# A change to a kernel

A Trainium2 kernel in Tile. Each change is traced through the code before it is run; then its result is given, and at the end why.

## The inputs

The reference program's inputs, by name, type and shape:

~~~text
x: float32 [8, 512, 256]
itok_B_0_7: int32 [8]
condB_tauraws: float32 [8]
cond_256: float32 [8, 64]
condB_bn2: float32 [8]
cond_1024: float32 [8, 256]
L0_cond_weight: float32 [8, 256, 256]
L0_cond_bias: float32 [8, 256]
L0_attn_Wq: float32 [256, 256]
L0_attn_Wk: float32 [256, 256]
L0_attn_Wv: float32 [256, 256]
L0_attn_Wo: float32 [256, 256]
L0_attn_G1: float32 [256, 16]
L0_attn_G2: float32 [16, 256]
L0_attn_gamma: float32 [256]
L0_attn_beta: float32 [256]
L0_attn_theta: float32 [16, 1, 16]
L0_cond2_tau_ctx: float32 []
L0_cond2_Wg: float32 [256, 512]
L0_cond2_bg: float32 [256]
L0_cond2_Wn1: float32 [64, 256]
L0_cond2_bn1: float32 [64]
L0_cond2_Wsoma: float32 [256, 256]
L0_cond2_bsoma: float32 [256]
L0_cond2_Wtemp: float32 [256, 256]
L0_cond2_btemp: float32 [256]
L0_cond2_Wout: float32 [256, 256]
L0_cond2_gamma: float32 [256]
L0_cond2_beta: float32 [256]
L0_ffn_w_gate: float32 [1024, 256]
L0_ffn_w_up: float32 [1024, 256]
L0_ffn_w_down: float32 [256, 1024]
~~~

## The kernel

This version passes the check below. Parts that the changes do not touch are left out, as marked.

~~~python
import heapq
import math
from contextlib import ExitStack
import concourse.bass as bass
import concourse.tile as tile
from concourse import mybir
from concourse.masks import make_identity
from concourse._compat import with_exitstack
F32 = mybir.dt.float32
BF = mybir.dt.bfloat16
I32 = mybir.dt.int32
AF = mybir.ActivationFunctionType
ALU = mybir.AluOpType
AX = mybir.AxisListType
P = 128
EPS = 1e-5
MAGIC = 12582912.0
CH = 32
TWO_PI_1 = 6.28125
TWO_PI_2 = 0.001934051513671875
TWO_PI_3 = 1.2556659146e-06
INV_TWO_PI = 0.15915494309189535
HALF_PI = 1.5707963267948966
PI_BELOW = 3.1415925
class Job:
    def __init__(self, engine, rank, made, cost, late):
        self.engine, self.rank, self.made, self.cost, self.late = engine, rank, made, cost, late
        self.waits, self.then, self.done, self.start = 0, [], False, None
class Plan:
    MATMULS = {"ptr": 0.069, "po": 0.028, "pg": 0.125, "pgt": 0.26, "pm": 0.26}
    TABLES = {AF.Gelu: 1, AF.Silu: 2, AF.Exp: 3, AF.Ln: 4, AF.Sin: 5}
    HOP = 0.09
    def __init__(self):
        self.now = 0.0
        self.count = 0
        self.events = []
        self.rank = (0, 0)
        self.queue = []
        self.ready = {e: [] for e in ("vector", "scalar", "gpsimd", "sync")}
        self.busy = dict.fromkeys(("tensor", "vector", "scalar", "gpsimd", "sync"), False)
        self.order = {e: [] for e in self.busy}
        self.uses = {}
        self.pitch = {}
        self.before = {}
        self.table = 0
        self.port = {"vector": 0.0, "gpsimd": 0.0}
        self.tiling = None
        self.idle_from = self.warm = self.transfers = 0.0
    def span(self, ap):
        (row, rows), *rest = ap.ap
        pitch = self.pitch.get(ap.name, row)
        part, lo = divmod(ap.offset, pitch)
        return part, part + row // pitch * (rows - 1) + 1, lo, lo + sum(abs(step) * (n - 1) for step, n in rest) + 1
    def pending(self, ap, reads=False):
        p, q, lo, hi = self.span(ap)
        uses = self.uses[ap.name] = [u for u in self.uses.get(ap.name, ()) if not u[1].done]
        return [
            job for (a, b, c, d), job, write in uses if (write or reads) and a < q and p < b and c < hi and lo < d
        ]
    def left(self, tile):
        return all(u[1].done for u in self.uses.get(tile.name, ()))
    def follow(self, new, old):
        self.before[new.name] = [u[1] for u in self.uses.get(old.name, ()) if not u[1].done]
    def add(self, engine, op, args, kw, made):
        on_chip = lambda v: isinstance(v, bass.AP) and v.space != bass.MemoryType.DRAM
        outs = [v for v in (args[0] if args else kw["out"], kw.get("accum_out")) if isinstance(v, bass.AP)]
# ... lines 67 to 86 left out
        needs = {j for v in ins for j in self.pending(v)}
# ... lines 88 to 132 left out
        done = end + job.late
# ... lines 134 to 142 left out
        self.now, kind, _, what = heapq.heappop(self.events)
# ... lines 144 to 149 left out
        what.done = True
# ... lines 151 to 180 left out
    def keep(self, tc):
        info = mybir.DependencyInfo(mybir.DependencyClass.NoSync, mybir.DependencyReason.SCHED_ONLY)
        for engine in ("tensor", "vector", "scalar", "gpsimd"):
            for before, after in zip(self.order[engine], self.order[engine][1:]):
                tc.add_manual_dep(after.ins, before.ins.name, info, reason="order of issue")
class Engine:
    def __init__(self, plan, name, engine):
        self.plan, self.name, self.engine = plan, name, engine
    def __getattr__(self, op):
        issue = getattr(self.engine, op)
        def planned(*args, **kw):
            made = issue(*args, **kw)
            if op != "value_load":
                self.plan.add(self.name, op, args, kw, made)
            return made
        return planned
class Pool:
    def __init__(self, plan, pool, bufs):
        self.plan, self.pool, self.bufs, self.last = plan, pool, bufs, {}
    def tile(self, shape, dtype, tag=None, name=None):
        made = self.pool.tile(shape, dtype, tag=tag or name, name=name)
        self.plan.pitch[made.name] = math.prod(shape[1:])
        last = self.last.setdefault(tag or name, [])
        if len(last) == self.bufs:
            old = next((t for t in last if t.space == bass.MemoryType.PSUM and self.plan.left(t)), last[0])
            last.remove(old)
            self.plan.follow(made, old)
        last.append(made)
        return made
    def free(self, tag):
        last = self.last.get(tag, ())
        return self.bufs - len(last) + sum(self.plan.left(t) for t in last)
@with_exitstack
def adaln_attn_ffn_kernel(ctx: ExitStack, tc: tile.TileContext, a: dict, out: bass.AP):
    nc = tc.nc
    x = a["x"]
    B, T, C = x.shape
    NT = T // P
    KC = C // P
    NS = a["weightT"].shape[0]
    H, HD = 16, 16
    NG = 4
    D = a["blend"].shape[0]
    HN = a["wn1T"].shape[1]
    INNER = a["w_gateT"].shape[1]
    KI = INNER // P
    plan = Plan()
    engines = {n: Engine(plan, n, getattr(nc, n)) for n in ("tensor", "vector", "scalar", "gpsimd", "sync")}
    te, ve, ac, gp, sy = engines.values()
    def pool(name, bufs, **kw):
        return Pool(plan, ctx.enter_context(tc.tile_pool(name=name, bufs=bufs, **kw)), bufs)
    cp = pool("const", 1)
    ps = pool("ps", 4, space=bass.MemoryType.PSUM)
    ps_t = pool("ps_t", 1, space=bass.MemoryType.PSUM)
    p1, p2, p3, p4, p6 = (pool(f"p{n}", n) for n in (1, 2, 3, 4, 6))
    def bank(name, dtype=F32):
        return ps.tile([P, 512 if dtype == F32 else 1024], dtype, tag="ps", name=name)
    def four_banks(name):
        return ps_t.tile([P, 4, 512], F32, tag="ptr", name=name)
    def written(*aps):
        return not any(plan.pending(v) for v in aps)
    def needs(*aps, banks=1, four=False, when=lambda: True):
        return lambda: when() and written(*aps) and (ps_t.free("ptr") if four else ps.free("ps") >= banks)
    def paced(*aps):
        return lambda: written(*aps) and not plan.ready["vector"]
    ident = cp.tile([P, P], F32, name="ident")
    make_identity(nc, ident)
    ones = cp.tile([P, P], F32, name="ones")
    ve.memset(ones, 1.0)
    minus_half = cp.tile([P, 1], F32, name="minus_half")
    ve.memset(minus_half, -0.5)
    minus_magic = cp.tile([P, 1], F32, name="minus_magic")
    ve.memset(minus_magic, -MAGIC)
    causal = cp.tile([P, 64], F32, name="causal")
    for r in range(2):
        gp.affine_select(
            out=causal[64 * r : 64 * (r + 1), :],
            in_=ones[64 * r : 64 * (r + 1), :64],
            pattern=[[1, 64]],
# ... lines 260 to 264 left out
    own = cp.tile([P, 2, 2, HD], F32, name="own")
# ... lines 266 to 268 left out
    sid_t = cp.tile([1, B], I32, name="sid_t")
    sy.dma_start(sid_t, a["sid"].rearrange("(o n) -> o n", o=1))
    def load_input(b):
        xs = p4.tile([P, NT, C], F32, tag="x", name=f"x_{b}")
        sy.dma_start(xs, x[b].rearrange("(t p) c -> p t c", p=P))
        sid = sy.value_load(sid_t[0:1, b : b + 1], min_val=0, max_val=NS - 1)
        wt = p1.tile([P, KC, C], F32, tag="wt", name=f"wt_{b}")
        sy.dma_start(
            wt,
            a["weightT"].rearrange("s (k p) o -> s p k o", p=P)[bass.ds(sid, 1)].rearrange("s p k o -> (s p) k o"),
        )
        bt = p2.tile([P, KC], F32, tag="bt", name=f"bt_{b}")
        sy.dma_start(bt, a["biasT"][bass.ds(sid, 1)].rearrange("s p k -> (s p) k"))
        return xs, wt, bt
    first_input = load_input(0)
    def load_w(name, src, eng=None):
        rows, cols = src.shape
        t = cp.tile([P, rows // P, cols], F32, name=name)
        (eng or sy).dma_start(t, src.rearrange("(k p) n -> p k n", p=P))
        return t
    def load_row(name, src):
        t = cp.tile([P, src.shape[0]], F32, name=name)
        sy.dma_start(t, src.partition_broadcast(P))
        return t
    theta_c = cp.tile([P, NG], F32, name="theta_c")
    ac.dma_start(theta_c, a["theta_c"])
    wkv = cp.tile([P, KC, 2, C], F32, name="wkv")
# ... lines 296 to 298 left out
    wo = load_w("wo", a["wo"])
    g1 = cp.tile([P, KC, 32], F32, name="g1")
    ve.memset(g1, 0.0)
    sy.dma_start(g1[:, :, :HD], a["g1"].rearrange("(k p) n -> p k n", p=P))
    g2 = cp.tile([64, C], F32, name="g2")
# ... lines 304 to 306 left out
    gamma_a = load_row("gamma_a", a["gamma_a"])
    beta_a = load_row("beta_a", a["beta_a"])
    w = {}
    tau = p1.tile([P, D + 1], F32, tag="tau", name="tau")
    sy.dma_start(tau, a["taus"].partition_broadcast(P))
    blend = p1.tile([D, C], F32, tag="ends", name="blend")
    sy.dma_start(blend, a["blend"])
    raws = {}
    def load_raw(n, *places):
        rows, cols = a[n].shape
        half = rows // P // 2
        raws[n] = [
            place.tile([P, half * cols], F32, tag=tag, name=f"{n}_raw_{s}") for s, (place, tag) in enumerate(places)
        ]
        for s, raw in enumerate(raws[n]):
            sy.dma_start(
                raw.rearrange("p (k n) -> p k n", k=half), a[n].rearrange("(s k p) n -> s p k n", p=P, s=2)[s]
            )
# ... lines 325 to 328 left out
    w["wn2"] = cp.tile([P, D], F32, name="wn2")
    w["bn1"] = cp.tile([P, 1], F32, name="bn1")
# ... lines 331 to 334 left out
    for n in ("bsoma", "btemp"):
        w[n] = cp.tile([P, KC], F32, name=n)
# ... lines 337 to 341 left out
    for n in ("gamma_c", "beta_c"):
        w[n] = load_row(n, a[n])
    def chunk(t):
        return slice(t * P, (t + 1) * P)
    diag = p1.tile([P, NG, P], F32, tag="tgate", name="diag")
# ... lines 347 to 350 left out
    posn = p1.tile([P, NT], F32, tag="posn", name="posn")
    gp.iota(posn, pattern=[[P, NT]], base=0, channel_multiplier=1, allow_small_or_imprecise_dtypes=True)
    half_pi = cp.tile([P, 1], F32, name="half_pi")
    ve.memset(half_pi, HALF_PI)
    ang = p1.tile([P, NT, H * HD], F32, tag="og", name="ang")
    turns = p1.tile([P, NT, H * HD], F32, tag="x2T", name="turns")
    cs = cp.tile([P, NT, NG * P], F32, name="cs")
    cs_by_head = cs.rearrange("p t (h d e) -> p (t h) d e", e=2, d=HD)
    for tp in range(NT // 2):
# ... lines 360 to 368 left out
        angle, turn = ang[:, two].rearrange("p t m -> p (t m)"), turns[:, two].rearrange("p t m -> p (t m)")
        ve.tensor_scalar(turn, angle, INV_TWO_PI, MAGIC, ALU.mult, ALU.add)
        ve.tensor_scalar(turn, turn, -MAGIC, None, ALU.add)
        for part in (TWO_PI_1, TWO_PI_2, TWO_PI_3):
# ... lines 373 to 375 left out
        heads = slice(2 * tp * H, (2 * tp + 2) * H)
# ... lines 377 to 380 left out
    csT = cp.tile([P, NG, T], F32, name="csT")
    def turned_table():
        for g in range(NG):
            pt = bank(f"pcs_{g}")
            for t in range(NT):
                te.transpose(pt[:, t * P : (t + 1) * P], cs[:, t, g * P : (g + 1) * P], ident)
            ac.copy(csT[:, g, :], pt)
    vz_bufs = []
    for i in range(3):
        vz = cp.tile([P, 2, H // 2, 4, HD], F32, name=f"vz{i}")
        gp.memset(vz, 0.0)
        vz_bufs.append(vz)
    def layer_stats(src, mv_row):
        st = p3.tile([P, nc.vector.BN_STATS_DIM], F32, tag="bn", name="bn")
        ve.bn_stats(st, src)
        ve.bn_aggr(mv_row, st)
    def layer_rstd(mv, name):
        r = p2.tile([P, 2], F32, tag="rstd", name=name)
        gp.tensor_scalar(r, mv[:, :, 1], 4.0 * EPS, None, ALU.add)
        gp.tensor_tensor(r, r, minus_half.to_broadcast([P, 2]), ALU.pow)
        return r
    def attention(b, xs, wt, bt):
        x2s[b] = xs
        xT = p1.tile([P, KC, T], F32, tag="xT", name=f"xT_{b}")
        for k in range(KC):
            pt = bank(f"pxT_{b}_{k}")
            for t in range(NT):
                te.transpose(pt[:, chunk(t)], xs[:, t, chunk(k)], ident)
            ac.copy(xT[:, k, :], pt)
        yield needs(xT, wt, banks=2)
        yT = p1.tile([P, KC, T], F32, tag="yT", name=f"yT_{b}")
        for o in range(KC):
            py = bank(f"py_{b}_{o}")
            for k in range(KC):
                te.matmul(py, wt[:, k, chunk(o)], xT[:, k, :], start=k == 0, stop=k == KC - 1)
            ac.activation(yT[:, o, :], py, AF.Identity, bias=bt[:, o : o + 1])
        wt_free[0] = b + 1
        yield needs(yT, banks=2)
        kTs, qTs, vzs, toks = {}, {}, {}, {}
        def project(t):
            tp, u = divmod(t, 2)
            pkv = bank(f"pkv_{b}_{t}")
            for k in range(KC):
                te.matmul(
                    pkv, yT[:, k, chunk(t)], wkv[:, k].rearrange("p e c -> p (e c)"), start=k == 0, stop=k == KC - 1
                )
            sg = p2.tile([P, H, HD], F32, tag="sg", name=f"sg_{b}_{t}")
            ac.activation(sg.rearrange("p h d -> p (h d)"), pkv[:, :C], AF.Silu)
            if u == 0:
                vzs[tp] = vz_bufs[(b * (NT // 2) + tp) % len(vz_bufs)]
                kTs[tp] = p2.tile([P, NG, 2 * P], F32, tag="kT", name=f"kT_{b}_{tp}")
            ac.copy(vzs[tp][:, u, :, 0:4:3, :], pkv[:, C:].rearrange("p (a e d) -> p a e d", e=2, d=HD))
            toks[t] = tok = p3.tile([P, NG * P], F32, tag="tok", name=f"ktok_{b}_{t}")
            gp.tensor_mul(
                tok.rearrange("p (h d e) -> p h d e", e=2, d=HD),
                sg.unsqueeze(3).to_broadcast([P, H, HD, 2]),
                cs[:, t, :].rearrange("p (h d e) -> p h d e", e=2, d=HD),
            )
        sqT = p1.tile([P, KC, T], F32, tag="xT", name=f"sqT_{b}")
        def queries(o):
            pq = bank(f"pq_{b}_{o}")
            for k in range(KC):
                te.matmul(pq, wq[:, k, chunk(o)], yT[:, k, :], start=k == 0, stop=k == KC - 1)
            ac.activation(sqT[:, o, :], pq, AF.Silu)
        def doubled(tp):
            half = slice(2 * P * tp, 2 * P * (tp + 1))
            qTs[tp] = qT = p2.tile([P, NG, 2 * P], F32, tag="qT", name=f"qT_{b}_{tp}")
            for e in range(2):
                for s in range(2):
                    sy.dma_start(qT[e::2, s::2, :], sqT[64 * s : 64 * (s + 1), :, half])
            gp.tensor_mul(qT, qT, csT[:, :, half])
        total = [None]
        sts = {}
        def turn(t):
            tp, u = divmod(t, 2)
            pt = bank(f"pkT_{b}_{t}")
            for g in range(NG):
                te.transpose(pt[:, chunk(g)], toks[t][:, chunk(g)], ident)
            ac.copy(kTs[tp][:, :, chunk(u)], pt.rearrange("p (g n) -> p g n", n=P))
        def states(t, tok):
            tp, u = divmod(t, 2)
            pst = [bank(f"pst_{b}_{t}_{r}")[:, :P].rearrange("p (g f) -> p g f", g=NG) for r in range(2)]
            for g in range(NG):
                for r, hh in ((0, 0), (1, 1), (0, 1), (1, 0)):
                    rows = slice(64 * r, 64 * (r + 1))
                    cols = slice(P * g + 64 * hh, P * g + 64 * (hh + 1))
                    te.matmul(
                        pst[r][64 * hh : 64 * (hh + 1), g, :],
                        tok[rows, cols],
                        vzs[tp][rows, u, 2 * g + hh, 0:4:3, :],
                        start=True,
                        stop=True,
                    )
            for r in range(2):
                c = 2 * t + r
                if c:
                    sts[c] = p6.tile([P, NG, 2, 2 * HD], F32, tag="st", name=f"st_{b}_{c}")
                    gp.tensor_mul(
                        sts[c],
                        total[0].rearrange("p (g f) -> p g f", g=NG).unsqueeze(2).to_broadcast([P, NG, 2, 2 * HD]),
                        own.rearrange("p h e d -> p h (e d)").unsqueeze(1).to_broadcast([P, NG, 2, 2 * HD]),
                    )
                if c == 2 * NT - 1:
                    break
                new = p3.tile([P, P], F32, tag="total", name=f"total_{b}_{c}")
                src = pst[r].rearrange("p g f -> p (g f)")
                if c:
                    ve.tensor_add(new, src, total[0])
                else:
                    ve.tensor_copy(new, src)
                total[0] = new
        ets, aTs = {}, {}
        def energies(tp, hh):
            kT, qT = kTs[tp], qTs[tp]
            pes = [bank(f"pe_{b}_{tp}_{2 * hh + e}").rearrange("p (g u n) -> p g u n", g=NG, u=2) for e in range(2)]
            for g in range(NG):
                for u in range(2):
                    for e, r in ((0, 0), (1, 1), (0, 1), (1, 0)):
                        rows = slice(32 * (2 * hh + e), 32 * (2 * hh + e + 1))
                        at = slice(P * u + 64 * r, P * u + 64 * (r + 1))
                        te.matmul(
                            pes[e][64 * r : 64 * (r + 1), g, u, :], kT[rows, g, at], qT[rows, g, at], start=True, stop=True
                        )
            for e in range(2):
                et = p4.tile([P, NG, 2, 64], F32, tag="et", name=f"et_{b}_{tp}_{2 * hh + e}")
                ve.tensor_mul(
                    et.rearrange("p g u n -> p (g u) n"),
                    pes[e].rearrange("p g u n -> p (g u) n"),
                    causal.unsqueeze(1).to_broadcast([P, 2 * NG, 64]),
                )
                ets[tp, hh, e] = et
        def output(tp):
            qT, vz = qTs[tp], vzs[tp]
            po = [bank(f"po_{b}_{tp}_{r}")[:, :256].rearrange("p (h u n) -> p h u n", h=2, u=2) for r in range(2)]
            begun = set()
            def out(half, pair, u, r, *factors, last):
                q = 32 * pair
                te.matmul(po[r][q : q + 32, half, u, :], *factors, start=(r, q) not in begun, stop=last)
                begun.add((r, q))
            for u in range(2):
                for r in range(2):
                    c = 4 * tp + 2 * u + r
                    if c:
                        at = slice(P * u + 64 * r, P * u + 64 * (r + 1))
                        for half in range(2):
                            for pair in range(4):
                                g, hh = 2 * half + pair // 2, pair % 2
                                out(half, pair, u, r, sts[c][:, g, hh, :], qT[:, g, at], last=False)
            for half in range(2):
                for u in range(2):
                    for e in range(2):
                        for turn in range(2):
                            for pair in range(4):
                                g, hh, r = 2 * half + pair // 2, pair % 2, (pair + turn) % 2
                                rows = slice(64 * r, 64 * (r + 1))
                                out(
                                    half,
                                    pair,
                                    u,
                                    r,
                                    vz[rows, u, 2 * g + hh, 2 * e : 2 * e + 2, :].rearrange("p e d -> p (e d)"),
                                    ets[tp, hh, e][rows, g, u, :],
                                    last=half == 1 and u == 1 and e == 1,
                                )
            aTs[tp] = p2.tile([P, 2, 2 * P], F32, tag="aT", name=f"aT_{b}_{tp}")
            for r in range(2):
                ac.copy(aTs[tp].rearrange("p h (u r n) -> p h u r n", u=2, r=2)[:, :, :, r, :], po[r])
        def turned(t):
            yield needs(toks[t])
            turn(t)
            yield needs(toks[t], vzs[t // 2], banks=2)
            states(t, toks[t])
        project(0)
        yield needs(yT)
        queries(0)
        yield needs(yT)
        queries(1)
        if b == 0:
            yield needs(cs, banks=4)
            turned_table()
        doubled(0)
        yield needs(yT)
        project(1)
        yield from turned(0)
        yield needs(yT)
        project(2)
        yield needs(when=lambda: tail[b - 1])
        doubled(1)
        yield from turned(1)
        yield needs(kTs[0], qTs[0], banks=2)
        energies(0, 0)
        yield needs(yT)
        project(3)
        yield from turned(2)
        yield needs(kTs[0], qTs[0], banks=2)
        energies(0, 1)
        yield needs(ets[0, 1, 0], ets[0, 1, 1], sts[3], banks=2, when=lambda: done[b - 1, "attention"])
        output(0)
        gp.tensor_add(xs, xs, beta_a.unsqueeze(1).to_broadcast([P, NT, C]))
        yield from turned(3)
        yield needs(yT)
        pg = bank(f"pg_{b}")[:64, : T // 2]
        for tp in range(NT // 2):
            for k in range(KC):
                for u in range(2):
                    te.matmul(
                        pg[32 * u : 32 * (u + 1), chunk(tp)],
                        g1[:, k, :],
                        yT[:, k, chunk(2 * tp + u)],
                        start=k == 0,
                        stop=k == KC - 1,
                    )
        g1T = p1.tile([64, T // 2], F32, tag="g1T", name=f"g1T_{b}")
        ac.copy(g1T, pg)
        head[b] = True
        yield needs(kTs[1], qTs[1], banks=2)
        energies(1, 0)
        yield needs(g1T, banks=2)
        pgts = [bank(f"pgt_{b}_{r}").rearrange("p (u c) -> p u c", u=2) for r in range(2)]
        for tp in range(NT // 2):
            for u in range(2):
                rows = slice(32 * u, 32 * (u + 1))
                te.matmul(pgts[u][:, tp, :], g1T[rows, chunk(tp)], g2[rows, :], start=True, stop=True)
        gates = []
        for r in range(2):
            gate = p2.tile([P, 2, C], F32, tag="gate", name=f"gate_{b}_{r}")
            ac.activation(gate, pgts[r], AF.Tanh, scale=0.5)
            gates.append(gate)
        yield needs(kTs[1], qTs[1], banks=2)
        energies(1, 1)
        og = p1.tile([P, NT, C], F32, tag="og", name=f"og_{b}")
        for tp in range(NT // 2):
            t = 2 * tp
            if tp == 1:
                yield needs(ets[1, 1, 0], ets[1, 1, 1], sts[7], banks=2)
                output(1)
                tail[b] = True
            yield needs(aTs[tp])
            pw = bank(f"pw_{b}_{t}").rearrange("p (t c) -> p t c", t=2)
            for u in range(2):
                for k in range(KC):
                    te.matmul(
                        pw[:, u, :], aTs[tp][:, k, chunk(u)], wo[:, k, :], start=k == 0, stop=k == KC - 1
                    )
            mv = p2.tile([P, 2, 2], F32, tag="mv", name=f"mv_{b}_{t}")
            for u in range(2):
                ve.scalar_tensor_tensor(
                    og[:, t + u, :], gates[u][:, tp, :], 1.0, pw[:, u, :], ALU.add, ALU.mult
                )
                layer_stats(og[:, t + u, :], mv[:, u, :])
            rstd = layer_rstd(mv, f"rstd_a{b}_{t}")
            for u in range(2):
                ve.scalar_tensor_tensor(
                    og[:, t + u, :], og[:, t + u, :], mv[:, u, 0:1], gamma_a, ALU.subtract, ALU.mult
                )
                ve.scalar_tensor_tensor(
                    xs[:, t + u, :], og[:, t + u, :], rstd[:, u : u + 1], xs[:, t + u, :], ALU.mult, ALU.add
                )
            normed[b] = tp + 1
    def setup_cond2():
        ids = p1.tile([P, 1], I32, tag="ids", name="ids")
        gp.iota(ids, pattern=[[0, 1]], base=0, channel_multiplier=1)
        def of_ids(mask, scale, offset, name):
            part = p1.tile([P, 1], I32, tag="part", name=f"part_{name}")
            ve.tensor_scalar(part, ids, mask, None, ALU.bitwise_and)
            v = p1.tile([P, 1], F32, tag=name, name=name)
            ve.tensor_scalar(v, part, scale, offset, ALU.mult, ALU.add)
            return v
        place = of_ids(CH - 1, 1.0, 0.0, "place")
        left = of_ids(CH - 1, -1.0, float(CH - 1), "left")
        lag = p1.tile([P, CH], F32, tag="lag", name="lag")
        gp.iota(lag, pattern=[[1, CH]], base=0, channel_multiplier=0, allow_small_or_imprecise_dtypes=True)
        ve.tensor_scalar(lag, lag, place, None, ALU.subtract)
        within = p1.tile([P, CH], F32, tag="within", name="within")
        ve.tensor_scalar(within, lag, 0.0, None, ALU.is_ge)
# ... lines 656 to 662 left out
        own_trace = p1.tile([P, D], F32, tag="own_trace", name="own_trace")
        gp.iota(own_trace, pattern=[[1, D]], base=0, channel_multiplier=0, allow_small_or_imprecise_dtypes=True)
        ve.tensor_scalar(own_trace, own_trace, trace, None, ALU.is_equal)
        posn = p1.tile([P, T], F32, tag="tgate", name="posn")
# ... lines 667 to 674 left out
        behind = p1.tile([P, T], F32, tag="cq", name="behind")
# ... lines 676 to 678 left out
        w["tail"] = cp.tile([P, 4, D], F32, name="tail")
# ... lines 680 to 683 left out
        w["bw_c"] = cp.tile([P, KC, D], F32, name="bw_c")
        bw = w["bw_c"]
        red = p1.tile([P, KC], F32, tag="red", name="red")
# ... lines 687 to 689 left out
        nsp = cp.tile([P, D + 1], F32, name="nsp")
# ... lines 691 to 696 left out
        nsp_r = p1.tile([P, 1], F32, tag="nsp_r", name="nsp_r")
        ve.tensor_reduce(nsp_r, own_trace, AX.X, ALU.add)
        tails = p1.tile([P, D], F32, tag="tails", name="tails")
# ... lines 700 to 702 left out
        w["alpha"] = cp.tile([P, 1], F32, name="alpha")
        ac.activation(w["alpha"], nsp[:, D : D + 1], AF.Exp)
        ac.activation(tails, tails, AF.Exp)
        w["reach"] = cp.tile([P, T], F32, name="reach")
        ac.activation(w["reach"], posn, AF.Exp, scale=nsp_r)
        w["decay"] = cp.tile([P, D, CH], F32, name="decay")
# ... lines 709 to 712 left out
            gp.tensor_copy(w["tail"][rows, r, :], tails[rows, :])
# ... lines 714 to 719 left out
        many = p1.tile([P, KC, P // D, D], F32, tag="ends", name="many")
        ve.tensor_copy(many, bw.unsqueeze(2).to_broadcast([P, KC, P // D, D]))
        w["bw_r"] = cp.tile([P, C], F32, name="bw_r")
# ... lines 723 to 728 left out
        means = p1.tile([P, KC], F32, tag="means", name="means")
# ... lines 730 to 733 left out
    def setup_ffn():
        w["wstep"] = cp.tile([P, 3], F32, name="wstep")
        for i, n in enumerate(("w_gateT", "w_upT", "w_downT")):
# ... lines 737 to 739 left out
            sums = p2.tile([P, 2], F32, tag="sums", name=f"sums_{i}")
# ... lines 741 to 748 left out
            inv = p2.tile([P, 1], F32, tag="winv", name=f"winv_{i}")
            ve.reciprocal(inv, mean)
            q = cp.tile([P, rows // P, cols], BF, name=n)
# ... lines 752 to 759 left out
    def cond2(b, part, parts):
        n = NT // parts
        tiles = range(part * n, (part + 1) * n)
        x2 = x2s[b]
        if part == 0:
            own2[b] = dict(
                xT=p1.tile([P, KC * T], F32, tag="x2T", name=f"x2T_{b}"),
                cT=p1.tile([P, KC * T], F32, tag="cT", name=f"cT_{b}"),
            )
        o2 = own2[b]
        def mine(name):
            return o2[name][:, part * KC * n * P : (part + 1) * KC * n * P].rearrange("p (k n) -> p k n", k=KC)
        def made(name, pool, shape, dtype=F32, tag=None):
            if part == 0:
                o2[name] = pool.tile(shape, dtype, tag=tag or name, name=f"{name}_{b}")
            return o2[name]
        def at(t):
            return chunk(t - tiles[0])
        xT, cT = mine("xT"), mine("cT")
        for k in range(KC):
            pt = bank(f"px2T_{b}_{part}_{k}")[:, : n * P]
            for t in tiles:
                te.transpose(pt[:, at(t)], x2[:, t, chunk(k)], ident)
            ac.copy(xT[:, k, :], pt)
            before = o2["cT"][:, (k + 1) * n * P - 1 : (k + 1) * n * P] if part else 0.0
            ve.tensor_tensor_scan(
                cT[:, k, :], w["alpha"].to_broadcast([P, n * P]), xT[:, k, :], before, ALU.mult, ALU.add
            )
        scanned[b] = part + 1
        yield needs(xT)
        ph = bank(f"ph_{b}_{part}")[:, : n * P // 2]
        for k in range(KC):
            for s in range(2):
                te.matmul(
                    ph[HN * s : HN * (s + 1), :],
                    w["wn1T"][:, k, :],
                    xT[:, k, s * (n * P // 2) : (s + 1) * (n * P // 2)],
                    start=k == 0,
                    stop=k == KC - 1,
                )
        h1 = p1.tile([P, T // 2], F32, tag="h1", name=f"h1_{b}_{part}")[:, : n * P // 2]
        ac.activation(h1, ph, AF.Gelu, bias=w["bn1"])
        yield needs(xT)
        made("soma", p2, [P, KC * T])
        soma = mine("soma")
        for o in range(KC):
            pso = bank(f"pso_{b}_{part}_{o}")[:, : n * P]
            for k in range(KC):
                te.matmul(pso, w["wsomaT"][:, k, chunk(o)], xT[:, k, :], start=k == 0, stop=k == KC - 1)
            ac.activation(soma[:, o, :], pso, AF.Gelu, bias=w["bsoma"][:, o : o + 1])
            yield needs(xT) if o + 1 < KC else needs(h1, banks=2, when=lambda: blended[b - 1])
        mod = made("mod", p2, [P, NT, D])[:, tiles[0] : tiles[0] + n]
        pms = [
            bank(f"pm_{b}_{part}_{s}")[:, : n // 2 * D].rearrange("p (t d) -> p t d", d=D) for s in range(2)
        ]
        for t in range(n // 2):
            for s in range(2):
                rows = slice(HN * s, HN * (s + 1))
                te.matmul(pms[s][:, t, :], h1[rows, chunk(t)], w["wn2"][rows, :], start=True, stop=True)
        for s in range(2):
            ve.tensor_add(
                mod[:, s * (n // 2) : (s + 1) * (n // 2), :],
                pms[s],
                w["bn2"].unsqueeze(1).to_broadcast([P, n // 2, D]),
            )
        ac.activation(mod, mod, AF.Tanh, scale=0.5)
        ve.tensor_scalar(mod, mod, 0.5, 1.0, ALU.mult, ALU.add)
        modt = made("modt", p1, [P, NT, 4, D])[:, tiles[0] : tiles[0] + n]
        gp.tensor_mul(
            modt, mod.unsqueeze(2).to_broadcast([P, n, 4, D]), w["tail"].unsqueeze(1).to_broadcast([P, n, 4, D])
        )
        dms = []
        for d in range(0, D, 4):
            dm = made(f"dm{d}", p2, [P, NT, 4, CH], tag="dm")[:, tiles[0] : tiles[0] + n]
            gp.tensor_mul(
                dm,
                w["decay"][:, d : d + 4].unsqueeze(1).to_broadcast([P, n, 4, CH]),
                mod[:, :, d : d + 4].unsqueeze(3).to_broadcast([P, n, 4, CH]),
            )
            dms.append(dm)
# ... lines 840 to 869 left out
        rows = slice(32 * tiles[0], 32 * (tiles[-1] + 1))
        ve.tensor_mul(ends[rows, :], pc[rows, :], w["bw_r"][rows, :])
        yield needs(ends, banks=2, when=lambda: ended[b] == part and done[b - 1, "cond2"])
        made("tempT", p1, [P, KC * T], tag="c2")
        tempT = mine("tempT")
        rows = slice(0, 32 * (tiles[-1] + 1))
# ... lines 876 to 885 left out
        ended[b] = part + 1
# ... lines 887 to 911 left out
        for o in range(KC):
# ... lines 913 to 922 left out
            gate = p1.tile([P, T], F32, tag="tgate", name=f"tgate_{b}_{part}_{o}")[:, : n * P]
            ac.activation(gate, pgt, AF.Tanh, bias=w["btemp"][:, o : o + 1], scale=0.5)
            ve.scalar_tensor_tensor(soma[:, o, :], gate, 1.0, soma[:, o, :], ALU.add, ALU.mult)
        yield needs(soma, when=lambda: begun[b - 1, "ffn"])
# ... lines 927 to 932 left out
        for t in tiles[::2]:
# ... lines 934 to 937 left out
            squares = p2.tile([P, 2], F32, tag="squares", name=f"squares_{b}_{t}")
# ... lines 939 to 945 left out
            rstd = p2.tile([P, 2], F32, tag="rstd_c", name=f"rstd_{b}_{t}")
# ... lines 947 to 968 left out
    def act_scales(amax, shape, name):
        ve.tensor_scalar(amax, amax, 1e-5, 1.0 / 127.0, ALU.max, ALU.mult)
        inv = p2.tile(shape, F32, tag="inv" + name[0], name=name)
        ve.reciprocal(inv, amax)
        return inv
    def ffn(b):
# ... lines 975 to 977 left out
        def inner(t):
            h = p2.tile([P, INNER], F32, tag="h", name=f"h_{b}_{t}")
# ... lines 980 to 993 left out
            hmax = p2.tile([P, 1], F32, tag="hmax", name=f"hmax_{b}_{t}")
            ve.tensor_reduce(hmax, h, AX.X, ALU.max, apply_absolute_value=True)
            hinv = act_scales(hmax, [P, 1], f"h_inv_{b}_{t}")
            hstep = p2.tile([P, 1], F32, tag="hstep", name=f"hstep_{b}_{t}")
            ve.tensor_scalar(hstep, hmax, w["wstep"][:, 2:3], None, ALU.mult)
            ve.tensor_scalar(h, h, hinv, MAGIC, ALU.mult, ALU.add)
            hq = p2.tile([P, INNER], BF, tag="hq", name=f"hq_{b}_{t}")
            ac.activation(hq, h, AF.Identity, bias=minus_magic)
            hqT = p2.tile([P, KI, P], BF, tag="hqT", name=f"hqT_{b}_{t}")
# ... lines 1003 to 1005 left out
        for t in range(NT):
# ... lines 1007 to 1009 left out
            yield needs(hqT)
            pd = bank(f"pd_{b}_{t}")[:, :C]
            for k in range(KI):
                te.matmul(pd, hqT[:, k, :], w["w_downT"][:, k, :], start=k == 0, stop=k == KI - 1)
            res = p2.tile([P, C], F32, tag="res", name=f"res_{b}_{t}")
            ve.scalar_tensor_tensor(res, pd, hstep, x2[:, t, :], ALU.mult, ALU.add)
            sy.dma_start(out[b, chunk(t), :], res)
    x2s, cqs, own2 = {}, {}, {}
    passed, blended, normed = {-1: True}, {-1: True}, dict.fromkeys(range(B), 0)
    for b in range(B):
        passed[b] = blended[b] = False
    scanned, ended, quantized = dict.fromkeys(range(B), 0), dict.fromkeys(range(B), 0), dict.fromkeys(range(B), 0)
    loaded = {0: first_input}
    wt_free = [0]
    head, tail, begun, done = {}, {}, {}, {}
    for b in range(-1, B):
        head[b] = tail[b] = b < 0
        for what in ("attention", "cond2", "ffn"):
            begun[b, what] = done[b, what] = b < 0
    done[0, "setup_cond2"] = done[0, "setup_ffn"] = False
    running = {}
    following = {"load": 1, "attention": 0, "cond2": 0, "ffn": 0}
    def start(rank, b, what, parts, ready):
        running[rank] = [ready, b, what, parts]
    def first(b, part, parts):
        x2 = x2s[b][:, part * NT // parts : (part + 1) * NT // parts]
        return needs(x2, banks=2, when=lambda: scanned[b] == part and normed[b] * parts > 2 * part)
    start((4, 0), 0, "setup_cond2", setup_cond2(), paced(blend, tau))
    start((4, 1), 0, "setup_ffn", setup_ffn(), paced())
    while True:
        b = following["load"]
        if b < B and wt_free[0] >= b and (b < 3 or done[max(b - 4, 0), "ffn"]):
            plan.rank = (3, b)
            loaded[b] = load_input(b)
            following["load"] += 1
        b = following["attention"]
        if b < B and b in loaded and head[b - 1]:
            start((3, b), b, "attention", attention(b, *loaded[b]), needs(loaded[b][0], banks=2))
            following["attention"] += 1
        b = following["cond2"]
        if b < B and normed[b] >= (2 if b + 1 < B else 1) and passed[b - 1] and done[0, "setup_cond2"] and done[0, "setup_ffn"]:
            parts = 1 if b + 1 < B else 2
            for part in range(parts):
                start((2, b, part), b, ("cond2", part), cond2(b, part, parts), first(b, part, parts))
            following["cond2"] += 1
        b = following["ffn"]
        if b < B and quantized[b] and done[b - 1, "ffn"]:
            start((1, b), b, "ffn", ffn(b), lambda: True)
            following["ffn"] += 1
        ripe = [] if plan.queue else [r for r in sorted(running) if running[r][0]()]
        if ripe:
            plan.rank = ripe[0]
            _, b, what, parts = running[ripe[0]]
            ready = next(parts, None)
            if ready is None:
                done[b, what] = True
                if what == ("cond2", 1 if b + 1 == B else 0):
                    done[b, "cond2"] = True
                del running[ripe[0]]
            else:
                running[ripe[0]][0] = ready
        elif plan.events:
# ... lines 1072 to 1076 left out
def kernel(**inputs):
# ... lines 1078 to 1081 left out
    L = "L0_"
# ... lines 1083 to 1120 left out
    for name, v in laid.items():
        v = np.ascontiguousarray(v)
        arrays[f"in_{name}_dram"] = v
        aps[name] = nc.dram_tensor(f"in_{name}_dram", v.shape, mybir.dt.from_np(v.dtype), kind="ExternalInput").ap()
    shape = i["x"].shape
    out = nc.dram_tensor("out_0_dram", shape, F32, kind="ExternalOutput").ap()
# ... lines 1127 to 1131 left out
~~~

## The check

Each version is built for the chip and then run in the instruction-level simulator with its race detector on. The run must end, and the outputs must be finite and agree with the reference within bounds. A version can fail by a data race, a semaphore race, a deadlock, NaN or inf, wrong values, a read of memory that it has not written, or a refusal by the build. The simulator fills memory that was never written with NaN and refuses most reads of bytes that still belong to an earlier tile. Tile gives a tile its slot at its first write; tiles of one tag take their slots in the order in which the code first writes them, while other ready work may be reordered; a deadlock over slots is found when the kernel is built. The race detector takes semaphore waits and drains, with what follows from them, as order. Queue order serves between TensorE's matmuls and transposes, except in the row-tile case below; on another engine it does not order a compute instruction's write after an earlier compute instruction's read, whatever the distance. It also counts as data races, when nothing orders them, two engines on one PSUM bank and 32-partition quadrant, reads included; two matmuls from different row tiles of one tiling mode into one bank and quadrant; and two Pool instructions in which different Q7 cores both read or both write the same 16 partitions, the cores being counted from each operand's start partition. A wait on an engine's compute instruction covers its earlier compute instructions. Most reads of SBUF or PSUM bytes last written under another tensor's name are refused, padding included.

## Change 1, to the kernel above

~~~diff
--- before.py
+++ after.py
@@ -27,7 +27,7 @@
         self.engine, self.rank, self.made, self.cost, self.late = engine, rank, made, cost, late
         self.waits, self.then, self.done, self.start = 0, [], False, None
 class Plan:
-    MATMULS = {"ptr": 0.069, "po": 0.028, "pg": 0.125, "pgt": 0.26, "pm": 0.26}
+    MATMULS = {"ptr": 0.069, "pe": 0.0248, "po": 0.028, "pg": 0.125, "pgt": 0.26, "pm": 0.26}
     TABLES = {AF.Gelu: 1, AF.Silu: 2, AF.Exp: 3, AF.Ln: 4, AF.Sin: 5}
     HOP = 0.09
     def __init__(self):
@@ -232,7 +232,7 @@
     cp = pool("const", 1)
     ps = pool("ps", 4, space=bass.MemoryType.PSUM)
     ps_t = pool("ps_t", 1, space=bass.MemoryType.PSUM)
-    p1, p2, p3, p4, p6 = (pool(f"p{n}", n) for n in (1, 2, 3, 4, 6))
+    p1, p2, p3, p4, p7 = (pool(f"p{n}", n) for n in (1, 2, 3, 4, 7))
     def bank(name, dtype=F32):
         return ps.tile([P, 512 if dtype == F32 else 1024], dtype, tag="ps", name=name)
     def four_banks(name):
@@ -428,7 +428,6 @@
             ac.activation(sg.rearrange("p h d -> p (h d)"), pkv[:, :C], AF.Silu)
             if u == 0:
                 vzs[tp] = vz_bufs[(b * (NT // 2) + tp) % len(vz_bufs)]
-                kTs[tp] = p2.tile([P, NG, 2 * P], F32, tag="kT", name=f"kT_{b}_{tp}")
             ac.copy(vzs[tp][:, u, :, 0:4:3, :], pkv[:, C:].rearrange("p (a e d) -> p a e d", e=2, d=HD))
             toks[t] = tok = p3.tile([P, NG * P], F32, tag="tok", name=f"ktok_{b}_{t}")
             gp.tensor_mul(
@@ -456,6 +455,8 @@
             pt = bank(f"pkT_{b}_{t}")
             for g in range(NG):
                 te.transpose(pt[:, chunk(g)], toks[t][:, chunk(g)], ident)
+            if u == 0:
+                kTs[tp] = p2.tile([P, NG, 2 * P], F32, tag="kT", name=f"kT_{b}_{tp}")
             ac.copy(kTs[tp][:, :, chunk(u)], pt.rearrange("p (g n) -> p g n", n=P))
         def states(t, tok):
             tp, u = divmod(t, 2)
@@ -474,7 +475,7 @@
             for r in range(2):
                 c = 2 * t + r
                 if c:
-                    sts[c] = p6.tile([P, NG, 2, 2 * HD], F32, tag="st", name=f"st_{b}_{c}")
+                    sts[c] = p7.tile([P, NG, 2, 2 * HD], F32, tag="st", name=f"st_{b}_{c}")
                     gp.tensor_mul(
                         sts[c],
                         total[0].rearrange("p (g f) -> p g f", g=NG).unsqueeze(2).to_broadcast([P, NG, 2, 2 * HD]),
@@ -490,25 +491,27 @@
                     ve.tensor_copy(new, src)
                 total[0] = new
         ets, aTs = {}, {}
-        def energies(tp, hh):
+        def energies(tp):
             kT, qT = kTs[tp], qTs[tp]
-            pes = [bank(f"pe_{b}_{tp}_{2 * hh + e}").rearrange("p (g u n) -> p g u n", g=NG, u=2) for e in range(2)]
+            pes = four_banks(f"pe_{b}_{tp}").rearrange("p j (g u n) -> p j g u n", g=NG, u=2)
             for g in range(NG):
                 for u in range(2):
-                    for e, r in ((0, 0), (1, 1), (0, 1), (1, 0)):
-                        rows = slice(32 * (2 * hh + e), 32 * (2 * hh + e + 1))
-                        at = slice(P * u + 64 * r, P * u + 64 * (r + 1))
-                        te.matmul(
-                            pes[e][64 * r : 64 * (r + 1), g, u, :], kT[rows, g, at], qT[rows, g, at], start=True, stop=True
-                        )
-            for e in range(2):
-                et = p4.tile([P, NG, 2, 64], F32, tag="et", name=f"et_{b}_{tp}_{2 * hh + e}")
+                    for turn in range(2):
+                        for j in range(4):
+                            r = (j + turn) % 2
+                            rows = slice(32 * j, 32 * (j + 1))
+                            at = slice(P * u + 64 * r, P * u + 64 * (r + 1))
+                            te.matmul(
+                                pes[64 * r : 64 * (r + 1), j, g, u, :], kT[rows, g, at], qT[rows, g, at], start=True, stop=True
+                            )
+            for hh in range(2):
+                et = p2.tile([P, 2, NG, 2, 64], F32, tag="et", name=f"et_{b}_{tp}_{hh}")
                 ve.tensor_mul(
-                    et.rearrange("p g u n -> p (g u) n"),
-                    pes[e].rearrange("p g u n -> p (g u) n"),
-                    causal.unsqueeze(1).to_broadcast([P, 2 * NG, 64]),
+                    et.rearrange("p e g u n -> p (e g u) n"),
+                    pes[:, 2 * hh : 2 * hh + 2].rearrange("p e g u n -> p (e g u) n"),
+                    causal.unsqueeze(1).to_broadcast([P, 4 * NG, 64]),
                 )
-                ets[tp, hh, e] = et
+                ets[tp, hh] = et
         def output(tp):
             qT, vz = qTs[tp], vzs[tp]
             po = [bank(f"po_{b}_{tp}_{r}")[:, :256].rearrange("p (h u n) -> p h u n", h=2, u=2) for r in range(2)]
@@ -539,7 +542,7 @@
                                     u,
                                     r,
                                     vz[rows, u, 2 * g + hh, 2 * e : 2 * e + 2, :].rearrange("p e d -> p (e d)"),
-                                    ets[tp, hh, e][rows, g, u, :],
+                                    ets[tp, hh][rows, e, g, u, :],
                                     last=half == 1 and u == 1 and e == 1,
                                 )
             aTs[tp] = p2.tile([P, 2, 2 * P], F32, tag="aT", name=f"aT_{b}_{tp}")
@@ -550,6 +553,46 @@
             turn(t)
             yield needs(toks[t], vzs[t // 2], banks=2)
             states(t, toks[t])
+        gates = []
+        ready = {"energies": 0, "gates": False}
+        def heads():
+            for tp in range(NT // 2):
+                yield needs(
+                    kTs.get(tp, xs),
+                    qTs.get(tp, xs),
+                    four=True,
+                    when=lambda: ready["energies"] > tp and written(kTs[tp], qTs[tp]) and done[b - 1, "heads"],
+                )
+                energies(tp)
+                yield needs(ets[tp, 0], ets[tp, 1], sts[4 * tp + 3], banks=2)
+                output(tp)
+                outputs[b] = tp + 1
+                if tp == 0:
+                    gp.tensor_add(xs, xs, beta_a.unsqueeze(1).to_broadcast([P, NT, C]))
+                    og = p1.tile([P, NT, C], F32, tag="og", name=f"og_{b}")
+                yield needs(aTs[tp], when=lambda: ready["gates"])
+                t = 2 * tp
+                pw = bank(f"pw_{b}_{t}").rearrange("p (t c) -> p t c", t=2)
+                for u in range(2):
+                    for k in range(KC):
+                        te.matmul(
+                            pw[:, u, :], aTs[tp][:, k, chunk(u)], wo[:, k, :], start=k == 0, stop=k == KC - 1
+                        )
+                mv = p2.tile([P, 2, 2], F32, tag="mv", name=f"mv_{b}_{t}")
+                for u in range(2):
+                    ve.scalar_tensor_tensor(
+                        og[:, t + u, :], gates[u][:, tp, :], 1.0, pw[:, u, :], ALU.add, ALU.mult
+                    )
+                    layer_stats(og[:, t + u, :], mv[:, u, :])
+                rstd = layer_rstd(mv, f"rstd_a{b}_{t}")
+                for u in range(2):
+                    ve.scalar_tensor_tensor(
+                        og[:, t + u, :], og[:, t + u, :], mv[:, u, 0:1], gamma_a, ALU.subtract, ALU.mult
+                    )
+                    ve.scalar_tensor_tensor(
+                        xs[:, t + u, :], og[:, t + u, :], rstd[:, u : u + 1], xs[:, t + u, :], ALU.mult, ALU.add
+                    )
+                normed[b] = tp + 1
         project(0)
         yield needs(yT)
         queries(0)
@@ -558,26 +601,22 @@
         if b == 0:
             yield needs(cs, banks=4)
             turned_table()
+        yield needs(when=lambda: outputs[b - 1] == 2) if 0 else needs(yT)
         doubled(0)
-        yield needs(yT)
         project(1)
         yield from turned(0)
         yield needs(yT)
         project(2)
-        yield needs(when=lambda: tail[b - 1])
-        doubled(1)
         yield from turned(1)
-        yield needs(kTs[0], qTs[0], banks=2)
-        energies(0, 0)
+        ready["energies"] = 1
+        start((1.5, b, 1), b, "heads", heads(), lambda: True)
         yield needs(yT)
         project(3)
+        yield needs(when=lambda: outputs[b - 1] == 2)
+        doubled(1)
         yield from turned(2)
-        yield needs(kTs[0], qTs[0], banks=2)
-        energies(0, 1)
-        yield needs(ets[0, 1, 0], ets[0, 1, 1], sts[3], banks=2, when=lambda: done[b - 1, "attention"])
-        output(0)
-        gp.tensor_add(xs, xs, beta_a.unsqueeze(1).to_broadcast([P, NT, C]))
         yield from turned(3)
+        ready["energies"] = 2
         yield needs(yT)
         pg = bank(f"pg_{b}")[:64, : T // 2]
         for tp in range(NT // 2):
@@ -593,50 +632,17 @@
         g1T = p1.tile([64, T // 2], F32, tag="g1T", name=f"g1T_{b}")
         ac.copy(g1T, pg)
         head[b] = True
-        yield needs(kTs[1], qTs[1], banks=2)
-        energies(1, 0)
-        yield needs(g1T, banks=2)
+        yield needs(g1T, banks=2, when=lambda: done[b - 1, "heads"])
         pgts = [bank(f"pgt_{b}_{r}").rearrange("p (u c) -> p u c", u=2) for r in range(2)]
         for tp in range(NT // 2):
             for u in range(2):
                 rows = slice(32 * u, 32 * (u + 1))
                 te.matmul(pgts[u][:, tp, :], g1T[rows, chunk(tp)], g2[rows, :], start=True, stop=True)
-        gates = []
         for r in range(2):
             gate = p2.tile([P, 2, C], F32, tag="gate", name=f"gate_{b}_{r}")
             ac.activation(gate, pgts[r], AF.Tanh, scale=0.5)
             gates.append(gate)
-        yield needs(kTs[1], qTs[1], banks=2)
-        energies(1, 1)
-        og = p1.tile([P, NT, C], F32, tag="og", name=f"og_{b}")
-        for tp in range(NT // 2):
-            t = 2 * tp
-            if tp == 1:
-                yield needs(ets[1, 1, 0], ets[1, 1, 1], sts[7], banks=2)
-                output(1)
-                tail[b] = True
-            yield needs(aTs[tp])
-            pw = bank(f"pw_{b}_{t}").rearrange("p (t c) -> p t c", t=2)
-            for u in range(2):
-                for k in range(KC):
-                    te.matmul(
-                        pw[:, u, :], aTs[tp][:, k, chunk(u)], wo[:, k, :], start=k == 0, stop=k == KC - 1
-                    )
-            mv = p2.tile([P, 2, 2], F32, tag="mv", name=f"mv_{b}_{t}")
-            for u in range(2):
-                ve.scalar_tensor_tensor(
-                    og[:, t + u, :], gates[u][:, tp, :], 1.0, pw[:, u, :], ALU.add, ALU.mult
-                )
-                layer_stats(og[:, t + u, :], mv[:, u, :])
-            rstd = layer_rstd(mv, f"rstd_a{b}_{t}")
-            for u in range(2):
-                ve.scalar_tensor_tensor(
-                    og[:, t + u, :], og[:, t + u, :], mv[:, u, 0:1], gamma_a, ALU.subtract, ALU.mult
-                )
-                ve.scalar_tensor_tensor(
-                    xs[:, t + u, :], og[:, t + u, :], rstd[:, u : u + 1], xs[:, t + u, :], ALU.mult, ALU.add
-                )
-            normed[b] = tp + 1
+        ready["gates"] = True
     def setup_cond2():
         ids = p1.tile([P, 1], I32, tag="ids", name="ids")
         gp.iota(ids, pattern=[[0, 1]], base=0, channel_multiplier=1)
@@ -1011,7 +1017,7 @@
             pd = bank(f"pd_{b}_{t}")[:, :C]
             for k in range(KI):
                 te.matmul(pd, hqT[:, k, :], w["w_downT"][:, k, :], start=k == 0, stop=k == KI - 1)
-            res = p2.tile([P, C], F32, tag="res", name=f"res_{b}_{t}")
+            res = p1.tile([P, C], F32, tag="res", name=f"res_{b}_{t}")
             ve.scalar_tensor_tensor(res, pd, hstep, x2[:, t, :], ALU.mult, ALU.add)
             sy.dma_start(out[b, chunk(t), :], res)
     x2s, cqs, own2 = {}, {}, {}
@@ -1021,10 +1027,10 @@
     scanned, ended, quantized = dict.fromkeys(range(B), 0), dict.fromkeys(range(B), 0), dict.fromkeys(range(B), 0)
     loaded = {0: first_input}
     wt_free = [0]
-    head, tail, begun, done = {}, {}, {}, {}
+    head, outputs, begun, done = {}, {}, {}, {}
     for b in range(-1, B):
-        head[b] = tail[b] = b < 0
-        for what in ("attention", "cond2", "ffn"):
+        head[b], outputs[b] = b < 0, 2 * (b < 0)
+        for what in ("attention", "heads", "cond2", "ffn"):
             begun[b, what] = done[b, what] = b < 0
     done[0, "setup_cond2"] = done[0, "setup_ffn"] = False
     running = {}
@@ -1043,7 +1049,7 @@
             loaded[b] = load_input(b)
             following["load"] += 1
         b = following["attention"]
-        if b < B and b in loaded and head[b - 1]:
+        if b < B and b in loaded and head[b - 1] and outputs[b - 1]:
             start((3, b), b, "attention", attention(b, *loaded[b]), needs(loaded[b][0], banks=2))
             following["attention"] += 1
         b = following["cond2"]
~~~

### Trace

1. The hunks in order.
- `MATMULS`: a cost key `"pe"`.
- Pools: `p6` becomes `p7`, holding tag `st`.
- `project` and `turn`: the creation of `kT` (tag `kT`, p2) moves to `turn`, at `u == 0`.
- `energies(tp)`: one `four_banks` tile (tag `ptr`) replaces two pairs of `ps` banks. `et` becomes `[P, 2, NG, 2, 64]` in p2.
- `output`: the index becomes `ets[tp, hh][rows, e, g, u, :]`.
- New generator `heads()`: energies, output, the beta add, `og`, `pw` and the norm.
- The attention body: `doubled(1)` moves after `project(3)`, `heads` is started, and the gate step waits on `done[b - 1, "heads"]`.
- `res` goes from p2 to p1.
- `tail` becomes `outputs`, `done` gains `"heads"`, and the start of attention also asks for `outputs[b - 1]`.

2. The cost key feeds the planner. A cost changes the order of issue, not the data dependencies. How the name is matched is in `cost`, which is left out.

3. Space. `st` has 4*2*32*4 = 1024 B per slot, so seven slots add 1024 B. `res` is 256*4 = 1024 B, and one slot fewer returns 1024 B. `et` was 4 * 2048 = 8192 B and is now 2 * 4096 = 8192 B. SBUF growth is zero. In PSUM, `ps` has 4 banks and `ps_t` has one tile of 4*512 fp32, which is 4 banks: 8 in all, as before.

4. `energies` by hand. Is the view legal? 512 = 4*2*64, so each bank j is filled as (g, u, n). First trip g=0, u=0, turn=0: j=0 writes rows 0-63 of bank 0 from row tile 0; j=1 writes rows 64-127 of bank 1; j=2 rows 0-63 of bank 2; j=3 rows 64-127 of bank 3. With turn=1 the halves swap. The last trip (g=3, u=1, turn=1, j=3) has r=0 and writes rows 0-63 of bank 3 at columns 448-511. Every (j, r, g, u) is written once: 4*2*4*2 = 64 matmuls covering all 4*512 columns on both halves. Bank j is written by row tile j alone, so no two row tiles meet in one bank and quadrant. `start=True` clears bits only, as the Trainium skill's PSUM page states, and nothing accumulates here.

5. The reader is `pes[:, 2 * hh : 2 * hh + 2]`. It has 2*4*2 = 16 blocks of 64, and `causal` is broadcast to `[P, 4 * NG, 64]`, 16 blocks too. The bank stride of 512 equals g*u*n, so `(e g u)` merges. There is one PSUM input and one SBUF input, with an SBUF output. For hh=0 the banks are 0 and 1; matmuls still running at the tail go to banks 2 and 3. No engine pair shares a bank there. j = 2*hh + e matches the old row numbering, and `ets[tp, hh][rows, e, g, u, :]` selects the same block.

6. Can the shared tag `ptr` interlock with the ffn? `energies` makes, fills and reads its tile in one step with no yield inside. `needs(..., four=True)` admits it only when the previous tile has no pending use. An ffn tile held over a yield would be a danger; the lines of `inner` that use four banks are partly left out. Its printed part has no yield, and `yield needs(hqT)` stands outside it. The transposes and matmuls are traced in code order on TensorE, so first writes keep that order.

7. Does `heads` read names before they exist? It starts after `yield from turned(1)`, when `sts[2]` and `sts[3]` exist. For tp=0, `kTs[0]` was made in turn(0) and `qTs[0]` in `doubled(0)`. For tp=1, `kTs.get(1, xs)` may fall back to `xs`, but the lambda asks `ready["energies"] > tp` before `kTs[tp]` and tests both again. `ready["energies"] = 2` follows turned(3), so `sts[7]` exists at `sts[4 * tp + 3]`. `gates` is indexed only after `ready["gates"]`. `start`, `outputs` and `done` are closure names bound before any generator runs. The local `turn` loop variable in `energies` shadows the function only there.

8. Slots of `st`. States make c = 1 (t=0), 2,3 (t=1), 4,5 (t=2) and 6,7 (t=3): seven per b. Output(0) reads 1..3 and output(1) reads 4..7. For b+1, st_1 needs st_1 of b released. Attention b+1 starts only with `outputs[b]` at least 1, so output(0) is already traced, and 1..3 reuse 1..3. st_4 comes in turned(2), after `outputs[b - 1] == 2`. The count fits exactly. With six slots, st_7 could depend on output(0) having been traced in the other generator; seven removes that.

9. `kT` and `qT`, two slots each. kT_{b+1}_0 and qT_{b+1}_0 follow the tp=0 tiles of b, last read in energies(0) and output(0), both traced. The tp=1 ones come after `outputs[b - 1] == 2`. The conditional `... if 0 else needs(yT)` simply yields `needs(yT)`, and attention's start condition covers `doubled(0)`.

10. `vz_bufs`, three const buffers, is a question of values, since slot tracking does not protect them. Pair n = 2b+tp overwrites pair n-3. b=2, tp=0 (n=4, buffer 1) overwrites n=1, that is b=0, tp=1. Attention(2) needs `outputs[1]`, heads(1) needed `done[0, "heads"]`, so output(1) of b=0 is traced. b=2, tp=1 (n=5, buffer 2) overwrites n=2, b=1, tp=0, covered by `outputs[1]`. For b=1, tp=1, n=3 goes over n=0, covered by `outputs[0]`. It closes.

11. Single-slot tags. `sqT` shares `xT`; its last readers are the DMAs of `doubled(1)`, now later but before `head[b] = True`, which attention(b+1) awaits. `yT` is last read by the `pg` matmuls, also before it. `g1T` of b+1 needs the `pgts` matmuls of b. Attention(b+1) passes `outputs[b] == 2` first, and heads(b) reaches output(1) only after `ready["gates"]`, set after those matmuls. `gate` has two slots, guarded by `done[b - 1, "heads"]`. `og`, `aT`, `et` and `mv` belong to heads, and heads(b) energies wait for `done[b - 1, "heads"]`. `tok` 3 takes the slot of `tok` 0, whose turn and states were traced earlier.

12. Can the generators wait in a ring? heads(b) waits for gates(b); gates(b) waits for heads(b-1) done; attention(b) waits for outputs of b-1; heads(b-1) waits for the energies and gates of attention(b-1), which had set `head`. Each arrow goes to a smaller b or to an attention step that waits only on a smaller b. Base values for b=-1 are `outputs = 2` and `done[..., "heads"] = True`. No ring is found.

13. `xs`. The beta add comes after output(0), long after the transposes of `xs` in attention's first step. The norm adds to it afterwards, and cond2 waits for `normed[b]`. The values are the same as before. It is one full-partition Pool instruction, starting at partition 0 like the other Pool operations of attention.

14. `res` in one slot. The next `ve.scalar_tensor_tensor` waits for the earlier output DMA, which depends only on the earlier write. That costs time and makes no cycle. The removed `done[b - 1, "attention"]` wait guarded what `done[b - 1, "heads"]` now guards.

15. Weighing. No fault is found. The riskiest new access is the `ptr` tile taken in turn by ffn and `energies`, closed by `four=True` with trace, fill and read in one step. The next is `st` across b, closed by `outputs[b - 1] == 2`. What remains open is the partly unseen use of `ptr` and a slot order in the planner. The forecast is that the check is met.

Verdict before the run: it passes the check (chance of passing: 84 in 100).

### Result

The version deadlocked.

~~~text
DeadlockException: Deadlock detected!
Tile h1_7_1_7683 (needed by I-7684, InstActivation from kernel.py::192) is waiting for a slot of tag 'h1' of pool 'p1' (bufs=1); all of that tag's slots are held by h1_7_0_7587.
If the tiles on a line above must be live at the same time, raise bufs= for their tag or give some of them another tag.
  line 1133, in kernel: with tile.TileContext(nc) as tc:
~~~

## Trying a fix

`h1_7_1` is the Gelu output of `cond2(7, 1, 2)`; the only slot of tag `h1` belongs to `h1_7_0` of part 0. Part 0 writes `h1` and then yields until `blended[6]`; only behind that yield stand the `pm` matmuls that read it. Part 1 may start once `scanned[7] == 1` and `normed[7]` is 2, and its step that writes `h1` asks only for `xT`. The new `heads`, of rank 1.5 ahead of `cond2`, likely brings `normed[7]` to 2 before `blended[6]`. Part 1's write is then placed ahead of part 0's reads, and the order that `keep` fixes closes the ring. A repair can hold part 1's write until those reads are traced. `ended[b] == part`, already asked later in part 1, proves this at the writing step and leaves `heads` alone.

~~~diff
--- before.py
+++ after.py
@@ -793,5 +793,5 @@
             )
         scanned[b] = part + 1
-        yield needs(xT)
+        yield needs(xT, when=lambda: ended[b] == part)
         ph = bank(f"ph_{b}_{part}")[:, : n * P // 2]
         for k in range(KC):
~~~

Part 0 sets `ended[7]` to 1 only after its `pm` matmuls are in the order, so the single `h1` slot can come free. For every part 0 the condition holds at once, since `ended` starts at 0. Part 0 waits on batch 6 and on no printed step of part 1, so no new ring appears. No space is added. The open risk is the left-out lines of `cond2` or another slot order under `heads`, hidden by this first fault. Chance of passing: 77 in 100.

The patched version passed the check.

The run confirms that holding part 1's write of `h1` behind `ended[b] == part` removes the deadlock; the patched version was not run on a chip. It cures the fault with more order than needed: `ended[b]` also waits for `done[b - 1, "cond2"]`, while the reads of `h1` end with the `pm` matmuls. Given up is part 1's overlap with part 0 up to there. A flag set right after those matmuls should be enough for `h1`. That `heads` brought `normed[7]` forward remains likely, not shown.

## Why change 1 failed

The rule that decides is that a tag with one slot turns the order of tracing into a dependency: the next tile's first write waits for every reader of the earlier tile, and those readers must not be ordered behind that write. It comes from `bufs=1` together with the order of issue that `keep` fixes per engine. Before the change, too, no printed flag protected `h1` between the two parts; only timing did, and when `normed` reaches 2 is one part of that timing.

On a chip. The build stops while the instructions are being ordered, so no program exists and nothing reaches a chip.

The trace in hindsight. No step visited `cond2`, apart from step 13's remark that it waits for `normed[b]`. Step 11 went through single-slot tags, but only those of attention and heads, and step 12's "No ring is found" considered only those generators. Step 2 rightly said that a cost changes the order of issue and not the data dependencies, but no step went on to ask what a new order does to the slots of the tags in `cond2`. Step 15's "No fault is found" therefore rested on an incomplete list, and its forecast that the check is met was wrong.

The printed code showed the gap: `scanned[b] = part + 1` is set before part 0 reaches `h1`, and the new `start((1.5, b, 1), b, "heads", heads(), lambda: True)` moves the code that sets `normed`, the other signal that `first` asks for. `follow` records only uses already traced, so the planner cannot see part 0's future reads.

To carry over. When a change re-ranks or splits generators that are traced in turn, list every tile held across a `yield` in all generators, the unedited ones included, with the number of slots of its tag. For each, check that the code order or a flag, not timing, keeps the later tile that needs its slot from being written ahead of a reader that the order of issue can hold behind that write. With one slot that later tile is the very next one of the tag.
